# A change to a kernel

A Trainium2 kernel in raw Bass for eight cores. Each change is traced through the code before it is run; then its result is given, and at the end why.

## The inputs

From the reference program:

~~~python
kernel_name = 'mk_prb_d1_jaxref_1024_0112c8'
def setup_inputs(seed: int = 0):
    np.random.seed(seed)
    _w = jnp.asarray
    def _L0_attn_setup():
        import jax, jax.numpy as jnp
        import numpy as np
        B, T = (4, 2048)
        D_MODEL = 1024
        N_HEADS = 8
        HEAD_DIM = 256
        KV_LRANK = 64
        def _orthogonalize_per_head(w):
            chunks = w.reshape(N_HEADS, HEAD_DIM, D_MODEL)
            def ns(m):
                A = m @ m.T
                Bm = 1.5 * jnp.eye(HEAD_DIM, dtype=m.dtype) - 0.5 * A
                return Bm @ m
            return jax.vmap(ns)(chunks).reshape(w.shape)
        key = jax.random.key(seed)
        ks = jax.random.split(key, 6)
        def lin(k, out_dim, in_dim):
            bound = 1.0 / np.sqrt(in_dim)
            return jax.random.uniform(k, (out_dim, in_dim), jnp.float32, -bound, bound)
        Wq = _orthogonalize_per_head(lin(ks[0], N_HEADS * HEAD_DIM, D_MODEL))
        return {'x': jax.random.normal(ks[1], (B, T, D_MODEL), jnp.float32), 'Wq': Wq, 'Wkv_down': lin(ks[2], KV_LRANK, D_MODEL), 'Wk_up': lin(ks[3], N_HEADS * HEAD_DIM, KV_LRANK), 'Wv_up': lin(ks[4], N_HEADS * HEAD_DIM, KV_LRANK), 'Wo': lin(ks[5], D_MODEL, N_HEADS * HEAD_DIM)}
    _L0_attn_in = _L0_attn_setup()
    def _L0_ffn_setup():
        import jax, jax.numpy as jnp
        import numpy as np
        BLOCK = 16
        _GRID = jnp.array([0.0, 0.5, 1.0, 1.5, 2.0, 3.0, 4.0, 6.0], dtype=jnp.float32)
        _MID = jnp.array([0.25, 0.75, 1.25, 1.75, 2.5, 3.5, 5.0], dtype=jnp.float32)
        def fp4_quant_dequant(x):
            shape = x.shape
            xb = x.reshape(shape[:-1] + (shape[-1] // BLOCK, BLOCK))
            scale = jnp.max(jnp.abs(xb), axis=-1, keepdims=True) / 6.0
            scale = jnp.maximum(scale, jnp.float32(1e-12))
            xn = xb / scale
            idx = jnp.searchsorted(_MID, jnp.abs(xn))
            q = _GRID[idx] * jnp.sign(xn) * scale
            return q.reshape(shape)
        def fp4_linear(x, w):
            xq = fp4_quant_dequant(x)
            wq = fp4_quant_dequant(w)
            return jnp.einsum('bsk,nk->bsn', xq, wq)
        key = jax.random.key(seed)
        k1, k2, k3, k4 = jax.random.split(key, 4)
        H, I = (1024, 2816)
        x = jax.random.normal(k1, (4, 4096, H), dtype=jnp.float32)
        w_gate = jax.random.normal(k2, (I, H), dtype=jnp.float32) * 0.02
        w_up = jax.random.normal(k3, (I, H), dtype=jnp.float32) * 0.02
        w_down = jax.random.normal(k4, (H, I), dtype=jnp.float32) * 0.02
        return {'x': x, 'w_gate': w_gate, 'w_up': w_up, 'w_down': w_down}
    _L0_ffn_in = _L0_ffn_setup()
    _d = {
        "L0_attn_x": _L0_attn_in["x"],
        "L0_attn_Wq": _L0_attn_in["Wq"],
        "L0_attn_Wkv_down": _L0_attn_in["Wkv_down"],
        "L0_attn_Wk_up": _L0_attn_in["Wk_up"],
        "L0_attn_Wv_up": _L0_attn_in["Wv_up"],
        "L0_attn_Wo": _L0_attn_in["Wo"],
        "L0_ffn_w_gate": _L0_ffn_in["w_gate"],
        "L0_ffn_w_up": _L0_ffn_in["w_up"],
        "L0_ffn_w_down": _L0_ffn_in["w_down"],
    }
    _x0 = _d["L0_attn_x"]
    _d["L0_attn_x"] = jax.random.normal(jax.random.fold_in(jax.random.key(seed), 1), (4, 4096, 1024), dtype=_x0.dtype)
    del _x0
    return _d
~~~

## The kernel

This version passes the check below. Parts that the changes do not touch are left out, as marked.

~~~python
import numpy as np
import contextlib
import concourse.bass as bass
import concourse.mybir as mybir
from concourse.bass_utils import run_bass_kernel_spmd
F32 = mybir.dt.float32
BF16 = mybir.dt.bfloat16
AF = mybir.ActivationFunctionType
ALU = mybir.AluOpType
AX = mybir.AxisListType
D = 1024
TC = 2048
TB = 4096
NH, HD = 8, 256
DQ = NH * HD
LR = 64
IF = 2816
KC = D // 128
SCALE = 1.0 / 16.0
BOUND2 = (SCALE * 1.02) ** 2
GRID = 2.0 ** 19
SIX = 6.0 * GRID
KADD = 12.5 * 2.0 ** 38
SHRINK = 1.0 - 2.0 ** -22
HCH = [(0, 512), (512, 512), (1024, 512), (1536, 512), (2048, 512), (2560, 256)]
HGR = [(0, 1024), (1024, 1024), (2048, 768)]
ORD = [0, 1, 2, 3, 4, 5, 6, 7, 8, 9, 10, 11, 12, 13, 14, 15]
VO_AT = {4: 0, 5: 1, 6: 2, 7: 3}
LOADS = [("x", 0), ("x", 1), ("x", 2), ("x", 3), ("w", 0), ("w", 1), ("x", 4), ("x", 5), ("w", 2), ("w", 3),
         ("x", 6), ("x", 7), ("w", 4), ("w", 5), ("w", 6), ("w", 7)] + [("x", p) for p in range(8, 16)]
LOAD_OF = {v: m for m, v in enumerate(LOADS)}
JOBS = """T0 T1 K0 T2 T3 W0 K1 Q00 T4 Q01 T5 K2 W1 Q02 Q10 T6 Q11 Q12 T7 W2 K3 Q20 Q03 Q13 W3 Q21 T8 Q22 Q23 T9
          Q30 T10 K4 Q31 T11 Q32 T12 K5 Q33 T13 T14 K6 K7 T15 K8""".split()
KCH = [(512 * c, 512) for c in range(7)] + [(3584, 256), (3840, 256)]
KBANK = [6, 7, 6, 7, 6, 7, 6, 7, 7]
KLAST = [0, 1, 2, 3, 4, 5, 6, 8]
QGROUPS = [["Q00"], ["Q01"], ["Q02", "Q10"], ["Q11"], ["Q12", "Q20"], ["Q03", "Q13", "Q21"], ["Q22"],
           ["Q23", "Q30"], ["Q31"], ["Q32"], ["Q33"]]
QGROUP_OF = {q: g for g, qs in enumerate(QGROUPS) for q in qs}
UNITS = [("g", i, 0, D) for i in range(22)] + [("u", i, 0, D) for i in range(22)]
K_GU = len(UNITS)
UNITS += [("x", t, 0, D) for t in ORD[:2]]
K_D = len(UNITS)
UNITS += [("d", i, c0, cl) for i in range(8) for c0, cl in HGR]
KF = len(UNITS)
for _i in range(16):
    if _i >= 1 and _i + 1 < 16:
        UNITS.append(("x", ORD[_i + 1], 0, D))
    UNITS += [("h", _i, c0, cl) for c0, cl in HGR]
NU = len(UNITS)
UNIT_OF = {u[:3]: k for k, u in enumerate(UNITS)}
EARLY = UNIT_OF[("h", 1, 0)]
EVENTS = [(it, c) for it in range(16) for c in range(32)]
NE = len(EVENTS)
def mains_before(job):
    return sum({"K": 1, "Q": 1, "W": 2}.get(b[0], 0) for b in JOBS[:JOBS.index(job)])
def norms_before(job):
    return sum(1 for b in JOBS[:JOBS.index(job)] if b[0] in "KQ")
def norms_of(job):
    return norms_before(job) + 1
def att_units(it):
    return range(KF * it // 16, KF * (it + 1) // 16)
def loads_before(k):
    return sum(1 for m in range(k % 3, k, 3) if UNITS[m][0] != "h")
def tokens_upto(k):
    return sum(1 for m in range(k + 1) if UNITS[m][0] == "x")
def at_once(k):
    return k == NU - 1 or (UNITS[k][:1] == ("h",) and UNITS[k][2] == HGR[2][0] and UNITS[k + 1][0] == "h")
class Count:
    def __init__(self):
        self.n = 0
    def up(self):
        self.n += 1
        return self.n
def build_program():
    nc = bass.Bass("TRN2", target_bir_lowering=False, dynamic_dma_scratch_size=8192)
    x_tok = nc.dram_tensor("x_tok", [16, 128, 2, D], F32, kind="ExternalInput").ap()
    Wq = nc.dram_tensor("Wq", [8, 128, 2, D], F32, kind="ExternalInput").ap()
    WkvT2 = nc.dram_tensor("WkvT2", [128, KC * 2 * LR], F32, kind="ExternalInput").ap()
    Wku = nc.dram_tensor("Wku", [128, 16 * LR], F32, kind="ExternalInput").ap()
    Wvu = nc.dram_tensor("Wvu", [128, 16 * LR], F32, kind="ExternalInput").ap()
    WoT = nc.dram_tensor("WoT", [4, 128, 4, D], F32, kind="ExternalInput").ap()
    Wg = nc.dram_tensor("Wg", [IF, D], F32, kind="ExternalInput").ap()
    Wu = nc.dram_tensor("Wu", [IF, D], F32, kind="ExternalInput").ap()
    Wd = nc.dram_tensor("Wd", [D, IF], F32, kind="ExternalInput").ap()
    constD = nc.dram_tensor("constD", [128, 168], F32, kind="ExternalInput").ap()
    o_out = nc.dram_tensor("o_out", [TC, D], F32, kind="ExternalOutput").ap()
    xq_scr = nc.dram_tensor("xq_scr", [TC, D], BF16, kind="Internal").ap()
    sums_scr = nc.dram_tensor("sums_scr", [16, 1024], F32, kind="Internal").ap()
    rcp_scr = nc.dram_tensor("rcp_scr", [16, 1024], F32, kind="Internal").ap()
    es = contextlib.ExitStack()
    def sem(name):
        return es.enter_context(nc.semaphore(name))
    def sems(name, n):
        return [sem(f"{name}{i}") for i in range(n)]
    def at(name, shape, dt, off):
        return nc.alloc_sbuf_tensor_at(name, shape, dt, offset=off)
    R0 = 8448
    WgT = at("WgT", [128, KC, IF], BF16, R0)
    WuT = at("WuT", [128, KC, IF], BF16, R0 + 45056)
    xnT = at("xnT", [128, KC, TB], BF16, R0)
    R1 = R0 + 90112
    xr = [at(f"xr{i}", [128, 2, D], F32, R0 + 65536 + 8192 * i if i < 3 else R1 + 8192 * (i - 3)) for i in range(7)]
    WdT = at("WdT", [128, 22, D], BF16, R1)
    WoB = at("WoB", [128, 16, D], BF16, R1)
# ... lines 106 to 111 left out
    latN = at("latN", [128, 32 * 128], BF16, R2 + 8192)
    hqT = [at(f"hqT{i}", [128, 22, 128], BF16, R2 + 5632 * i) for i in range(2)]
    gs = [at(f"gs{i}", [128, 512], F32, R2 + 11264 + 2048 * i) for i in range(2)]
    R3 = R2 + 16640
    qT = at("qT", [128, 4, TC], BF16, R3)
    Wvo = at("Wvo", [128, 4, D], BF16, R3 + 16384)
    R4 = R3 + 26624
    Wq_b = [at("Wq_b0", [128, 4, D], BF16, R3 + 16384), at("Wq_b1", [128, 4, D], BF16, R3 + 59392 + 1472)]
    win = [at(f"win{i}", [128, D], F32, R4 + 4096 * i) for i in range(3)]
    Mb = [at("Mb0", [128, D], BF16, R4 + 12288), at("Mb1", [128, D], BF16, R3 + 24576)]
    wqo = [at(f"wqo{i}", [128, D], BF16, R4 + 14336 + 2048 * i) for i in range(2)]
    P = [at(f"P{i}", [128, D], BF16, R4 + 18432 + 2048 * i) for i in range(4)]
    xnb = [at(f"xnb{i}", [128, D], BF16, R4 + 18432 + 2048 * i) for i in range(4)]
    xo = [at(f"xo{i}", [128, D], F32, R4 + 18432 + 4096 * i) for i in range(2)]
    sraw = at("sraw", [128, 512], F32, R4 + 26624)
    hqo = wqo + [at("hqo2", [128, D], BF16, R4 + 28672)]
    st = [at(f"st{i}", [128, 2, 2, 6], F32, R4 + 26624 + 96 * i) for i in range(2)]
    mv = at("mv", [128, 32, 2], F32, R4 + 26816)
    sd = at("sd", [128, 32], F32, R4 + 27072)
    km = at("km", [128, 8], F32, R4 + 27200)
    qm = at("qm", [128, 11], F32, R4 + 27424)
    kmx = at("kmx", [128, 1], F32, R4 + 27264)
    qmx = at("qmx", [128, 1], F32, R4 + 27296)
    b2 = at("b2", [128, 1], F32, R4 + 27328)
    bs = at("bs", [128, 1], F32, R4 + 27360)
    diag = at("diag", [128, 8], F32, R4 + 27392)
    rbc = at("rbc", [128, 512], F32, R4 + 28672)
    sq = [at(f"sq{i}", [128, 512], BF16, R4 + 28672 + 1024 * i) for i in range(2)]
    xqT = [at(f"xqT{i}", [128, KC, 128], BF16, R4 + (30720, 26624)[i]) for i in range(2)]
    const = at("const", [128, 168], F32, R4 + 30720)
    ident = at("ident", [128, 128], BF16, R4 + 31392)
    sel = at("sel", [128, 32], BF16, R4 + 31648)
    selk = at("selk", [128, 128], BF16, R4 + 31712)
    ones = at("ones", [128, 128], F32, R4 + 31968)
    R5 = R4 + 32768
    powr = at("powr", [128, 4], F32, R5)
    negB = at("negB", [128, 4], F32, R5 + 32)
    rstd = at("rstd", [128, 32], F32, R5 + 64)
    nmr = at("nmr", [128, 32], F32, R5 + 192)
    bm2 = at("bm2", [128, 64, 2], F32, R5 + 320)
    bmgs = [at(f"bmg{i}", [128, 64], F32, (R5 + 832, R5 + 1088, R5 + 1536)[i]) for i in range(3)]
    rcp = at("rcp", [128, 64], F32, R2 + 16384)
    rs = at("rs", [128, 2, 8], F32, R5 + 1344)
    rrs = at("rrs", [128, 2, 8], F32, R5 + 1408)
    ps = es.enter_context(nc.psum_tensor("ps", [128, 8, 512], F32))
    psT = ps.bitcast(BF16)
    d_const, d_wkv, d_wku, d_wvu = [sem(n) for n in ("d_const", "d_wkv", "d_wku", "d_wvu")]
    d_x = sems("d_x", 7)
    d_xl, d_sl = sem("d_xl"), sem("d_sl")
    d_latn = sems("d_latn", 8)
    s_cast, s_wcast, s_qmax, s_kmax = [sem(n) for n in ("cast", "wcast", "qmax", "kmax")]
    d_woj = sems("d_woj", 4)
    d_win = sems("d_win", 3)
    d_qo = sems("d_qo", 2)
    d_ho = sems("d_ho", 3)
    d_sum, d_rs, d_rcp, d_rbc = [sem(n) for n in ("d_sum", "d_rs", "d_rcp", "d_rbc")]
    d_xqT = sems("d_xqT", 2)
    d_xo = sems("d_xo", 2)
    d_st = sems("d_st", 2)
    s_prep, s_con, s_mv, s_sd, s_nm, s_rs, s_apply, s_tr, s_trev = [
        sem(n) for n in ("prep", "con", "mv", "sd", "nm", "rs", "apply", "tr", "trev")]
    s_main, s_mainev, s_wab, s_wabev, s_sq, s_nrm = [
        sem(n) for n in ("main", "mainev", "wab", "wabev", "sq", "nrm")]
    s_b2, s_bs, s_diag, s_bb, s_negb = [sem(n) for n in ("b2", "bs", "diag", "bb", "negb")]
    s_sco, s_exp, s_av, s_sev, s_rec, s_ctx, s_vo, s_voev = [
        sem(n) for n in ("sco", "exp", "av", "sev", "rec", "ctx", "vo", "voev")]
    s_dv, s_w, s_mp, s_ma, s_q, s_f, s_xn = [sem(n) for n in ("dv", "w", "mp", "ma", "q", "f", "xn")]
    s_bm, s_cl = sem("bm"), sem("cl")
    s_gu, s_sil, s_h, s_dn, s_out = [sem(n) for n in ("gu", "sil", "h", "dn", "out")]
    def tokens(t):
        return x_tok[t // 2, :, t % 2, :]
    def pair_landed(p):
        m = LOAD_OF[("x", p)]
        return d_x[m % 7], 16 * (m // 7 + 1)
    def unit_rows(k):
        kind, i, c0, cl = UNITS[k]
        if kind == "x":
            return tokens(i)
        return {"g": Wg, "u": Wu, "d": Wd}[kind][i * 128:(i + 1) * 128, c0:c0 + cl]
    def out_of(k):
        if k < KF:
            return wqo[k % 2], d_qo[k % 2], 16 * (k // 2)
        return hqo[(k - KF) % 3], d_ho[(k - KF) % 3], 16 * ((k - KF) // 3)
    def bmg(k):
        return bmgs[k % 3]
    N_MAIN = 9 + 16 + 8
    with nc.Block() as blk:
        @blk.sync
        def _(e):
            def load_part(m):
                kind, i = LOADS[m]
                if m >= 7:
                    before, b = LOADS[m - 7]
                    if before == "w":
                        e.wait_ge(s_cast, b + 1)
                    else:
                        e.wait_ge(s_apply, 2 * b + 2)
                if kind == "w":
                    e.dma_start(out=xr[m % 7][:, :, :], in_=Wq[i]).then_inc(d_x[m % 7], 16)
                elif i < 15:
                    e.dma_start(out=xr[m % 7][:, :, :], in_=x_tok[i]).then_inc(d_x[m % 7], 16)
                else:
                    e.dma_start(out=xr[m % 7][:, 0, :], in_=tokens(30)).then_inc(d_x[m % 7], 16)
                    e.dma_start(out=xr[m % 7][:, 1, :], in_=tokens(31)).then_inc(d_xl, 16)
            def load(k):
                if k > 2:
                    e.wait_ge(s_q, k - 2)
                e.dma_start(out=win[k % 3][:, 0:UNITS[k][3]], in_=unit_rows(k)).then_inc(d_win[k % 3], 16)
            def put(k):
                kind, i, c0, cl = UNITS[k]
                e.wait_ge(s_f, k + 1)
                buf, done, _ = out_of(k)
                if kind == "x":
                    e.dma_start(out=xq_scr[i * 128:(i + 1) * 128, :], in_=buf[:, :]).then_inc(done, 16)
                    return
                if kind == "g":
                    dst = WgT[:, :, i * 128:(i + 1) * 128]
                elif kind == "u":
                    dst = WuT[:, :, i * 128:(i + 1) * 128]
                elif kind == "d":
                    dst = WdT[:, c0 // 128:(c0 + cl) // 128, i * 128:(i + 1) * 128]
                else:
                    dst = hqT[i % 2][:, c0 // 128:(c0 + cl) // 128, :]
                e.dma_start(out=dst, in_=buf[:, 0:cl], transpose=True).then_inc(done, 16)
            def lat_transpose(c):
                e.wait_ge(s_mainev, mains_before(f"K{KLAST[c]}") + 1)
                e.dma_start(out=latN[:, c * 512:(c + 1) * 512].rearrange("p (k m) -> p k m", m=128)[:, :, 64:128],
                            in_=latT2[0:64, c * 512:(c + 1) * 512], transpose=True).then_inc(d_latn[c], 16)
            def load_xqT(i):
                t = ORD[i]
                _, done, before = out_of(UNIT_OF[("x", t, 0)])
                e.wait_ge(done, before + 16)
                e.dma_start(out=xqT[i % 2][:, :, :], in_=xq_scr[t * 128:(t + 1) * 128, :], transpose=True).then_inc(d_xqT[i % 2], 16)
            e.dma_start(out=const[:], in_=constD).then_inc(d_const, 16)
            for m in range(len(LOADS)):
                load_part(m)
# ... lines 248 to 278 left out
                put(k)
                if kind == "x":
                    e.wait_ge(s_gu, 6 * (ORD.index(i) - 1))
                    load_xqT(ORD.index(i))
            e.wait_ge(s_out, 17)
            e.dma_start(out=o_out[ORD[15] * 128:(ORD[15] + 1) * 128, 512:1024], in_=xo[1][:, 512:1024]).then_inc(d_sl, 16)
            e.wait_ge(d_sl, 16)
        @blk.gpsimd
        def _(e):
            e.memset(powr[:, 0:2], -0.5).then_inc(s_prep, 1)
            e.memset(powr[:, 2:4], 0.5).then_inc(s_prep, 1)
            e.memset(ones[:], 1.0).then_inc(s_prep, 1)
            e.memset(selk[:], 0.5).then_inc(s_prep, 1)
            e.memset(bm2[:, :, 1], 6e-12).then_inc(s_prep, 1)
            e.memset(latN[:].rearrange("p (k m) -> p k m", m=128)[:, :, 0:64], 1.0).then_inc(s_prep, 1)
            def rescale(k):
                F = UNITS[k][3]
                NB = F // 16
                dst, done, before = out_of(k)
                e.wait_ge(s_q, k + 1)
                if before:
                    e.wait_ge(done, before)
                e.tensor_tensor(out=dst[:, 0:F].rearrange("p (b w) -> p b w", w=16),
                                in0=Mb[k % 2][:, 0:F].rearrange("p (b w) -> p b w", w=16),
                                in1=bmg(k)[:, 0:NB].unsqueeze(2).broadcast_to([128, NB, 16]),
                                op=ALU.mult).then_inc(s_f, 1)
            def normal(k, src):
                c = UNITS[k][1]
                e.tensor_scalar(out=win[k % 3][:, :], in0=src, scalar1=nmr[:, c:c + 1], scalar2=rstd[:, c:c + 1],
                                op0=ALU.add, op1=ALU.mult).then_inc(s_xn, 1)
            e.wait_ge(s_prep, 6)
            def inverse_deviation(n, c0, cl):
                c = slice(c0, c0 + cl)
                e.wait_ge(s_mv, c0 + cl)
                e.tensor_scalar(out=sd[:, c], in0=mv[:, c, 1], scalar1=1e-5, scalar2=1.0, op0=ALU.add,
                                op1=ALU.mult).then_inc(s_sd, 1)
                e.wait_ge(s_sd, n + 1)
                e.tensor_tensor(out=rstd[:, c], in0=sd[:, c], in1=powr[:, 0:cl], op=ALU.pow).then_inc(s_rs, 1)
                e.wait_ge(s_rs, n + 1)
            def apply(t):
                if t >= 4:
                    e.wait_ge(s_tr, t - 3)
                e.tensor_scalar(out=xnb[t % 4][:, :], in0=xr[LOAD_OF[("x", t // 2)] % 7][:, t % 2, :],
                                scalar1=mv[:, t, 0:1], scalar2=rstd[:, t:t + 1], op0=ALU.subtract,
                                op1=ALU.mult).then_inc(s_apply, 1)
            for p in range(15):
                inverse_deviation(p, 2 * p, 2)
                apply(2 * p)
                apply(2 * p + 1)
            for t in (30, 31):
                inverse_deviation(t - 15, t, 1)
                apply(t)
            e.tensor_scalar(out=nmr[:, :], in0=mv[:, :, 0], scalar1=-1.0, scalar2=1.0, op0=ALU.mult,
                            op1=ALU.mult).then_inc(s_nm, 1)
            e.wait_ge(s_nm, 1)
            e.wait_ge(s_b2, 1)
            e.tensor_tensor(out=bs[:, :], in0=b2[:, :], in1=powr[:, 2:3], op=ALU.pow).then_inc(s_bs, 1)
            def load_wo(n):
                j, h = n // 2, 2 * (n % 2)
                e.dma_start(out=WoB[:, 4 * j + h:4 * j + h + 2, :], in_=WoT[j, :, h:h + 2, :]).then_inc(d_woj[j], 16)
            def sums_out(it):
                e.wait_ge(s_sev, it + 1)
                for a in range(2):
                    e.dma_start(out=sums_scr[it:it + 1, a * 512:(a + 1) * 512],
                                in_=sraw[64 * a:64 * a + 1, :]).then_inc(d_sum, 16)
            def sums_spread(it):
                e.wait_ge(d_sum, 32 * (it + 1))
                e.dma_start(out=rs[:, it % 2, :],
                            in_=sums_scr[it:it + 1, :].rearrange("o (p f) -> (o p) f", p=128)).then_inc(d_rs, 16)
            def inverse_out(it):
                e.wait_ge(s_rec, it + 1)
                e.dma_start(out=rcp_scr[it:it + 1, :].rearrange("o (p f) -> (o p) f", p=128),
                            in_=rrs[:, it % 2, :]).then_inc(d_rcp, 16)
            def inverse_spread(it):
                e.wait_ge(d_rcp, 16 * (it + 1))
                if it >= 1:
                    e.wait_ge(s_ctx, it)
                e.dma_start(out=rbc[0:64, :], in_=rcp_scr[it:it + 1, 0:512].broadcast_to([64, 512])).then_inc(d_rbc, 16)
                e.dma_start(out=rbc[64:128, :], in_=rcp_scr[it:it + 1, 512:1024].broadcast_to([64, 512])).then_inc(d_rbc, 16)
            def square(k):
                cl = UNITS[k][3]
                e.wait_ge(s_w, k + 1)
                if k >= 2:
                    e.wait_ge(s_f, k - 1)
                e.tensor_tensor(out=Mb[k % 2][:, 0:cl], in0=win[k % 3][:, 0:cl], in1=win[k % 3][:, 0:cl],
                                op=ALU.mult).then_inc(s_mp, 1)
            def clamp(k):
                NB = UNITS[k][3] // 16
                if k >= 3:
                    e.wait_ge(s_f, k - 2)
                e.wait_ge(s_bm, k)
                e.tensor_scalar(out=bmg(k)[:, 0:NB], in0=bm2[:, 0:NB, 0], scalar1=6e-12, scalar2=1.0, op0=ALU.max,
                                op1=ALU.mult).then_inc(s_cl, 1)
            PIECES = {(0, 0): 0, (0, 1): 1, (0, 2): 2, (0, 3): 3, (1, 2): 4, (1, 3): 5, (2, 2): 6, (2, 3): 7}
            e.wait_ge(s_main, N_MAIN)
# ... lines 374 to 392 left out
            sums_spread(15)
            inverse_out(15)
            inverse_spread(15)
            e.wait_ge(s_av, 512)
            def load_xo(i):
                if i >= 2:
                    e.wait_ge(d_st[i % 2], 16 * (i // 2))
                e.dma_start(out=xo[i % 2][:, :], in_=tokens(ORD[i])).then_inc(d_xo[i % 2], 16)
            def store(i):
                t = ORD[i]
                e.wait_ge(s_out, i + 1)
                e.dma_start(out=o_out[t * 128:(t + 1) * 128, :], in_=xo[i % 2][:, :]).then_inc(d_st[i % 2], 16)
            load_xo(0)
            load_xo(1)
            for k in (KF - 2, KF - 1):
                e.wait_ge(out_of(k)[1], out_of(k)[2] + 16)
            for k in range(KF, NU):
                kind, i, c0, _ = UNITS[k]
                if k == KF + 2:
                    e.wait_ge(s_ctx, 16)
                if not at_once(k):
                    e.wait_ge(s_w, k + 2)
                rescale(k)
                if kind == "h" and c0 == 0 and i >= 2:
                    store(i - 2)
                if kind == "h" and c0 == HGR[1][0] and i >= 2:
                    load_xo(i)
                if kind == "h" and c0 == 0 and k + 3 < NU and UNITS[k + 3][0] == "x":
                    e.wait_ge(d_win[k % 3], 16 * (loads_before(k + 3) + 1))
                    normal(k + 3, win[k % 3][:, :])
            store(14)
            e.wait_ge(s_out, 16)
            e.dma_start(out=o_out[ORD[15] * 128:(ORD[15] + 1) * 128, 0:512], in_=xo[1][:, 0:512]).then_inc(d_st[1], 16)
            e.wait_ge(d_st[0], 128)
            e.wait_ge(d_st[1], 128)
        @blk.tensor
        def _(e):
            def transposes(p):
                for t in (2 * p, 2 * p + 1):
                    e.wait_ge(s_apply, t + 1)
                    if t >= 2:
                        e.wait_ge(s_trev, t - 1)
                    for c in range(KC):
                        mm = e.transpose(psT[:, 2 + t % 2, c * 128:(c + 1) * 128],
                                         xnb[t % 4][:, c * 128:(c + 1) * 128], ident[:, :])
                    mm.then_inc(s_tr, 1)
            def norm(job):
                r = norms_before(job)
                e.wait_ge(s_sq, r + 1)
                if job[0] == "K":
                    ci = int(job[1:])
                    if 2 <= ci < 8:
                        e.wait_ge(s_kmax, ci - 1)
                    c0, cl = KCH[ci]
                    s0 = c0 % 512
                    e.matmul(ps[:, KBANK[ci], s0:s0 + cl], selk[:, :], sq[r % 2][:, 0:cl],
                             start=True, stop=True).then_inc(s_nrm, 1)
                else:
                    j, g = int(job[1]), QGROUP_OF[job]
                    if g >= 2:
                        e.wait_ge(s_qmax, g - 1)
                    e.matmul(ps[32 * j:32 * j + 32, 4 + g % 2, :], sel[:, :], sq[r % 2][:, :],
                             start=True, stop=True).then_inc(s_nrm, 1)
            def main(job, w, c0, cl):
                n = mains_before(job)
                if n >= 2:
                    e.wait_ge(s_mainev, n - 1)
                for kc in range(KC):
                    mm = e.matmul(ps[:, n % 2, 0:cl], w(kc), xnT[:, kc, c0:c0 + cl],
                                  start=(kc == 0), stop=(kc == KC - 1))
                mm.then_inc(s_main, 1)
            def wab(job):
                n, j = mains_before(job), int(job[1])
                if j == 0:
                    e.wait_ge(s_wcast, 2)
                e.wait_ge(s_cast, 2 * j + 2)
                for half in range(2):
                    if n + half >= 2:
                        e.wait_ge(s_mainev, n + half - 1)
# ... lines 472 to 479 left out
                    mm.then_inc(s_main, 1)
            e.wait_ge(s_prep, 6)
            e.wait_ge(s_con, 4)
            def keep_running(n):
                for _ in range(n):
                    e.matmul(ps[:, 7, 0:128], selk[:, :], ident[:, :], start=True, stop=True)
            IDLE = {"T0": 64, "T1": 16, "K0": 16}
            last = None
            for job in JOBS:
# ... lines 489 to 491 left out
                if job[0] == "K":
                    ci = int(job[1:])
                    c0, cl = KCH[ci]
                    if ci == 0:
                        e.wait_ge(s_wcast, 1)
                    e.wait_ge(s_trev, (c0 + cl) // 128)
                    main(job, lambda kc: Wkv_b[:, kc * 128:(kc + 1) * 128], c0, cl)
                if job[0] == "W":
                    wab(job)
                if job[0] == "Q":
                    j, qc = int(job[1]), int(job[2])
                    e.wait_ge(s_mainev, mains_before(f"W{j}") + 2)
                    e.wait_ge(s_trev, 4 * qc + 4)
                    main(job, lambda kc: Wab[:, j, kc, :], 512 * qc, 512)
                if last is not None:
                    norm(last)
                last = job if job[0] in "KQ" else None
            norm(last)
            def scores(ev):
                it, c = EVENTS[ev]
                qc, j = it // 4, it % 4
                for a in range(2):
                    r = slice(64 * a, 64 * a + 64)
                    mm = e.matmul(ps[:, 2 * (ev % 2) + a, :], latT2[r, c * 128:(c + 1) * 128],
                                  qT[r, j, qc * 512:(qc + 1) * 512], start=True, stop=True)
                mm.then_inc(s_sco, 1)
            def wvo(it, n, m):
                j, b = VO_AT[it], 4 + 2 * ((it + 1) % 2)
                if n == 0 and m == 0:
                    e.wait_ge(d_wvu, 16)
                    e.wait_ge(d_woj[j], 32)
                    e.wait_ge(s_ctx, it)
                for h in range(2):
                    hc = (2 * j + h) * 2 + m
                    mm = e.matmul(ps[h * 64:(h + 1) * 64, b + n, :], Wvu_b[:, hc, :],
                                  WoB[:, hc, n * 512:(n + 1) * 512], start=(m == 0), stop=(m == 1))
                if n == 1 and m == 1:
                    mm.then_inc(s_vo, 1)
# ... lines 530 to 611 left out
            for k in (K_GU - 2, K_GU - 1):
                e.wait_ge(out_of(k)[1], out_of(k)[2] + 16)
            for t in range(16):
                gate_up(t)
                if t == 1:
                    for k in (KF - 2, KF - 1):
                        e.wait_ge(out_of(k)[1], out_of(k)[2] + 16)
                if t >= 1:
                    down(t - 1)
            last_down()
        @blk.scalar
        def _(e):
            e.preload_act_table(AF.Exp)
            def evict_t(p):
                for t in (2 * p, 2 * p + 1):
                    e.wait_ge(s_tr, t + 1)
                    e.activation(out=xnT[:, :, t * 128:(t + 1) * 128],
                                 in_=psT[:, 2 + t % 2, :].rearrange("p (c n) -> p c n", c=KC),
                                 func=AF.Identity).then_inc(s_trev, 1)
            def evict_main(job, dst, cl):
                n, r = mains_before(job), norms_before(job)
                src = ps[:, n % 2, 0:cl]
                e.wait_ge(s_main, n + 1)
                if r >= 2:
                    e.wait_ge(s_nrm, r - 1)
                e.activation(out=sq[r % 2][:, 0:cl], in_=src, func=AF.Square).then_inc(s_sq, 1)
                e.activation(out=dst, in_=src, func=AF.Identity).then_inc(s_mainev, 1)
            def evict_wab(job):
                n, j = mains_before(job), int(job[1])
                for half in range(2):
                    e.wait_ge(s_main, n + half + 1)
                    e.activation(out=Wab[:, j, 4 * half:4 * half + 4, :].rearrange("p k m -> p (k m)"),
                                 in_=ps[:, (n + half) % 2, :], func=AF.Identity).then_inc(s_mainev, 1)
            def square(k):
                cl = UNITS[k][3]
                e.wait_ge(s_w, k + 1)
                if k >= 2:
                    e.wait_ge(s_f, k - 1)
                e.activation(out=Mb[k % 2][:, 0:cl], in_=win[k % 3][:, 0:cl], func=AF.Square).then_inc(s_ma, 1)
            for job in JOBS:
                if job[0] == "T":
                    evict_t(int(job[1:]))
                if job == "T0":
                    e.wait_ge(d_wkv, 16)
                    e.activation(out=Wkv_b[:, :], in_=win[1][:, :], func=AF.Identity).then_inc(s_wcast, 1)
                    e.wait_ge(d_wku, 16)
                    e.activation(out=Wku_b[:, :], in_=win[2][:, :], func=AF.Identity).then_inc(s_wcast, 1)
                if job[0] == "K":
                    c0, cl = KCH[int(job[1:])]
                    evict_main(job, latT2[:, c0:c0 + cl], cl)
                if job[0] == "W":
                    evict_wab(job)
                if job[0] == "Q":
                    j, qc = int(job[1]), int(job[2])
                    evict_main(job, qT[:, j, qc * 512:(qc + 1) * 512], 512)
            e.wait_ge(s_negb, 1)
            for ev in range(NE):
                src = ps[:, 2 * (ev % 2):2 * (ev % 2) + 2, :]
                it, c = EVENTS[ev]
                g = 32 * it + c
                if g >= 4:
                    e.wait_ge(s_av, g - 3)
                e.wait_ge(s_sco, ev + 1)
                j = it % 4
                e.activation(out=P[g % 4][:, :].rearrange("p (c n) -> p c n", c=2), in_=src, func=AF.Exp,
                             bias=negB[:, j:j + 1], scale=SCALE).then_inc(s_exp, 1)
            e.preload_act_table(AF.Silu)
            def silu(i, g):
                for ci in (2 * g, 2 * g + 1):
                    cg, cl = 6 * i + ci, HCH[ci][1]
                    e.wait_ge(s_gu, cg + 1)
                    if cg >= 2:
                        e.wait_ge(s_h, cg - 1)
                    e.activation(out=gs[cg % 2][:, 0:cl], in_=ps[:, 2 * (cg % 3), 0:cl], func=AF.Silu).then_inc(s_sil, 1)
            for i in range(16):
                k1 = UNIT_OF[("h", i, 0)]
                if k1 == EARLY:
                    silu(i, 0)
                if UNITS[k1 - 1][0] == "x":
                    square(k1 - 1)
# ... lines 692 to 699 left out
        def _(v):
            dv = Count()
            def blocks(k):
                F = UNITS[k][3]
                return win[k % 3][:, 0:F].rearrange("p (b w) -> p b w", w=16)
            def block_max(k):
                NB = UNITS[k][3] // 16
                v.tensor_reduce(out=bm2[:, 0:NB, 0], in_=blocks(k), axis=AX.X, op=ALU.max,
                                apply_absolute_value=True).then_inc(s_dv, 1)
                if k >= 3:
                    v.wait_ge(s_f, k - 2)
                v.wait_ge(s_dv, dv.up())
                v.tensor_reduce(out=bmg(k)[:, 0:NB], in_=bm2[:, 0:NB, :], axis=AX.X, op=ALU.max).then_inc(s_dv, 1)
                v.wait_ge(s_dv, dv.up())
                v.reciprocal(rcp[:, 0:NB], bmg(k)[:, 0:NB]).then_inc(s_dv, 1)
                return dv.up()
            def unit_max(k):
                v.tensor_reduce(out=bm2[:, 0:UNITS[k][3] // 16, 0], in_=blocks(k), axis=AX.X, op=ALU.max,
                                apply_absolute_value=True).then_inc(s_bm, 1)
            def inverse(k):
                NB = UNITS[k][3] // 16
                v.wait_ge(s_cl, k)
                v.reciprocal(rcp[:, 0:NB], bmg(k)[:, 0:NB]).then_inc(s_dv, 1)
                return dv.up()
            def to_unit(k, ready):
                NB = UNITS[k][3] // 16
                v.wait_ge(s_dv, ready)
                v.scalar_tensor_tensor(out=blocks(k), in0=blocks(k), scalar=-SHRINK * SIX,
                                       in1=rcp[:, 0:NB].unsqueeze(2).broadcast_to([128, NB, 16]),
                                       op0=ALU.mult, op1=ALU.mult).then_inc(s_w, 1)
            def to_grid_up(k):
                F = UNITS[k][3]
                if k < KF:
                    v.wait_ge(s_mp, k + 1)
                else:
                    v.wait_ge(s_ma, k - KF + 1)
                v.scalar_tensor_tensor(out=win[k % 3][:, 0:F], in0=Mb[k % 2][:, 0:F], scalar=KADD,
                                       in1=win[k % 3][:, 0:F], op0=ALU.add, op1=ALU.add).then_inc(s_dv, 1)
                return dv.up()
            def to_grid_down(k, up):
                F = UNITS[k][3]
                v.wait_ge(s_dv, up)
                v.scalar_tensor_tensor(out=Mb[k % 2][:, 0:F], in0=Mb[k % 2][:, 0:F], scalar=KADD,
                                       in1=win[k % 3][:, 0:F], op0=ALU.add, op1=ALU.subtract).then_inc(s_q, 1)
            def to_grid(k):
                to_grid_down(k, to_grid_up(k))
            def from_grid(k):
                F = UNITS[k][3]
                NB = F // 16
                dst, done, before = out_of(k)
                v.wait_ge(s_q, k + 1)
                if before:
                    v.wait_ge(done, before)
                v.scalar_tensor_tensor(out=dst[:, 0:F].rearrange("p (b w) -> p b w", w=16),
                                       in0=Mb[k % 2][:, 0:F].rearrange("p (b w) -> p b w", w=16),
                                       scalar=1.0 if UNITS[k][0] == "x" else 1.0 / (SIX * SIX),
                                       in1=bmg(k)[:, 0:NB].unsqueeze(2).broadcast_to([128, NB, 16]),
                                       op0=ALU.mult, op1=ALU.mult).then_inc(s_f, 1)
            def key_norms(c):
                v.wait_ge(s_nrm, norms_of(f"K{KLAST[c]}"))
                v.tensor_reduce(out=km[:, c:c + 1], in_=ps[:, 6 + c % 2, :], axis=AX.X, op=ALU.max).then_inc(s_kmax, 1)
            def query_norms(g):
                v.wait_ge(s_nrm, norms_of(QGROUPS[g][-1]))
                v.tensor_reduce(out=qm[:, g:g + 1], in_=ps[:, 4 + g % 2, :], axis=AX.X, op=ALU.max).then_inc(s_qmax, 1)
            def statistics(n, p, tiles):
                for a in tiles:
                    for hf in range(2):
                        v.bn_stats(out=st[n % 2][:, a, hf, :],
                                   in_=xr[LOAD_OF[("x", p)] % 7][:, a, hf * 512:(hf + 1) * 512]).then_inc(s_dv, 1)
                        dv.up()
                v.wait_ge(s_dv, dv.n)
                for a in tiles:
                    v.bn_aggr(out=mv[:, 2 * p + a, :], in_=st[n % 2][:, a, :, :]).then_inc(s_mv, 1)
            def pair(p):
                v.wait_ge(*pair_landed(p))
                v.wait_ge(s_dv, dv.n)
                if p >= 2:
                    v.wait_ge(s_mv, 2 * p - 2)
                statistics(p, p, (0, 1))
            def cast(j):
                for h in (2 * j, 2 * j + 1):
                    m = LOAD_OF[("w", h)]
                    v.wait_ge(d_x[m % 7], 16 * (m // 7 + 1))
                    if j >= 2:
                        v.wait_ge(s_main, mains_before(f"W{j - 2}") + 2)
                    v.tensor_copy(out=Wq_b[j % 2][:, 2 * (h % 2):2 * (h % 2) + 2, :], in_=xr[m % 7][:, :, :]).then_inc(s_cast, 1)
            v.wait_ge(s_prep, 6)
            v.wait_ge(d_const, 16)
            v.tensor_copy(out=ident[:, :], in_=const[:, 8:136]).then_inc(s_con, 1)
            v.tensor_copy(out=sel[:, :], in_=const[:, 136:168]).then_inc(s_con, 1)
            v.memset(ps[:, 4, :], 0.0).then_inc(s_con, 1)
            v.memset(ps[:, 5, :], 0.0).then_inc(s_con, 1)
            pair(0)
            pair(1)
# ... lines 794 to 823 left out
            v.wait_ge(s_dv, dv.n)
            v.wait_ge(s_mv, 28)
            statistics(15, 15, (0,))
            v.wait_ge(d_xl, 16)
            v.wait_ge(s_mv, 30)
            statistics(16, 15, (1,))
            key_norms(4)
# ... lines 831 to 844 left out
            v.tensor_scalar(out=b2[:, :], in0=qmx[:, :], scalar1=kmx[:, 0:1], scalar2=BOUND2,
                            op0=ALU.mult, op1=ALU.mult).then_inc(s_b2, 1)
            v.wait_ge(s_bs, 1)
            v.tensor_scalar(out=diag[:, :], in0=const[:, 0:8], scalar1=bs[:, 0:1], scalar2=-1.0,
                            op0=ALU.mult, op1=ALU.mult).then_inc(s_diag, 1)
            v.wait_ge(s_bb, 1)
            v.tensor_reduce(out=negB[:, :], in_=ps[:, 6, 0:8].rearrange("p (j a) -> p j a", a=2), axis=AX.X,
                            op=ALU.min).then_inc(s_negb, 1)
            def sums_evict(it):
                v.wait_ge(s_av, 32 * (it + 1))
                if it >= 1:
                    v.wait_ge(d_sum, 32 * it)
                v.tensor_copy(out=sraw[:, :], in_=ps[:, 5 + 2 * (it % 2), :]).then_inc(s_sev, 1)
            def recip(it):
                v.wait_ge(d_rs, 16 * (it + 1))
                v.reciprocal(rrs[:, it % 2, :], rs[:, it % 2, :]).then_inc(s_rec, 1)
            def context_evict(it):
                qc, j = it // 4, it % 4
                v.wait_ge(d_rbc, 32 * (it + 1))
                v.tensor_tensor(out=qT[:, j, qc * 512:(qc + 1) * 512], in0=ps[:, 4 + 2 * (it % 2), :], in1=rbc[:, :],
                                op=ALU.mult).then_inc(s_ctx, 1)
            def wvo_evict(j):
                v.wait_ge(s_vo, j + 1)
                v.tensor_copy(out=Wvo[:, j, :].rearrange("p (c n) -> p c n", c=2),
                              in_=ps[:, 6 - 2 * (j % 2):8 - 2 * (j % 2), :]).then_inc(s_voev, 1)
# ... lines 870 to 896 left out
            def add(i):
                v.wait_ge(s_dn, i + 1)
                v.wait_ge(d_xo[i % 2], 16 * (i // 2 + 1))
                v.tensor_tensor(out=xo[i % 2][:, :].rearrange("p (c n) -> p c n", c=2),
                                in0=xo[i % 2][:, :].rearrange("p (c n) -> p c n", c=2), in1=ps[:, 6:8, :],
                                op=ALU.add).then_inc(s_out, 1)
            def products(k):
                _, i, g0, _ = UNITS[k]
                for ci in (g0 // 512, g0 // 512 + 1):
                    cg = 6 * i + ci
                    c0, cl = HCH[ci]
                    v.wait_ge(s_sil, cg + 1)
                    v.tensor_tensor(out=win[k % 3][:, c0 - g0:c0 - g0 + cl], in0=gs[cg % 2][:, 0:cl],
                                    in1=ps[:, 2 * (cg % 3) + 1, 0:cl], op=ALU.mult).then_inc(s_h, 1)
            for k in range(KF, NU):
                kind, i, g0, _ = UNITS[k]
                if kind == "x":
                    if k + 1 == EARLY:
                        products(EARLY)
                    v.wait_ge(s_xn, tokens_upto(k))
                else:
                    if k != EARLY:
                        products(k)
# ... lines 920 to 938 left out
    es.close()
    return nc
def make_inputs(inputs):
    x = np.asarray(inputs["L0_attn_x"], np.float32)
# ... lines 943 to 956 left out
    def rows(w, n):
        return np.ascontiguousarray(w.reshape(-1, n, 128, w.shape[1]).transpose(0, 2, 1, 3))
    shared = dict(
        Wq=rows(Wq, 2), WkvT2=rows(np.concatenate([Wkv.T, Wkv.T], 1), 8).reshape(128, -1),
# ... lines 961 to 964 left out
    for c in range(8):
# ... lines 966 to 970 left out
        in_maps.append(m)
    return in_maps
def kernel(**inputs):
    in_maps = make_inputs(inputs)
    nc = build_program()
    res = run_bass_kernel_spmd(nc, in_maps, core_ids=list(range(8)))
    out = np.empty((4, TB, D), np.float32)
    for c in range(8):
        b, hf = c // 2, c % 2
        out[b, hf * TC:(hf + 1) * TC] = np.asarray(res.results[c]["o_out"], np.float32)
    return out
~~~

## The check

Each version is built for the chip and then run in the instruction-level simulator with its race detector on. The run must end, and the outputs must be finite and agree with the reference within bounds. A version can fail by a data race, a semaphore race, a deadlock, NaN or inf, wrong values, a read of memory that it has not written, or a refusal by the build. The simulator fills memory that was never written with NaN and refuses most reads of bytes that still belong to an earlier tile.

## Change 1, to the kernel above

~~~diff
--- before.py
+++ after.py
@@ -31,6 +31,7 @@
 LOAD_OF = {v: m for m, v in enumerate(LOADS)}
 JOBS = """T0 T1 K0 T2 T3 W0 K1 Q00 T4 Q01 T5 K2 W1 Q02 Q10 T6 Q11 Q12 T7 W2 K3 Q20 Q03 Q13 W3 Q21 T8 Q22 Q23 T9
           Q30 T10 K4 Q31 T11 Q32 T12 K5 Q33 T13 T14 K6 K7 T15 K8""".split()
+SPLIT = 4
 KCH = [(512 * c, 512) for c in range(7)] + [(3584, 256), (3840, 256)]
 KBANK = [6, 7, 6, 7, 6, 7, 6, 7, 7]
 KLAST = [0, 1, 2, 3, 4, 5, 6, 8]
@@ -148,6 +149,7 @@
     negB = at("negB", [128, 4], F32, R5 + 32)
     rstd = at("rstd", [128, 32], F32, R5 + 64)
     nmr = at("nmr", [128, 32], F32, R5 + 192)
+    shift = at("shift", [128, 8], F32, R4 + 27456 + 32)
     bm2 = at("bm2", [128, 64, 2], F32, R5 + 320)
     bmgs = [at(f"bmg{i}", [128, 64], F32, (R5 + 832, R5 + 1088, R5 + 1536)[i]) for i in range(3)]
     rcp = at("rcp", [128, 64], F32, R2 + 16384)
@@ -168,8 +170,9 @@
     d_xqT = sems("d_xqT", 2)
     d_xo = sems("d_xo", 2)
     d_st = sems("d_st", 2)
-    s_prep, s_con, s_mv, s_sd, s_nm, s_rs, s_apply, s_tr, s_trev = [
-        sem(n) for n in ("prep", "con", "mv", "sd", "nm", "rs", "apply", "tr", "trev")]
+    s_prep, s_con, s_mv, s_sd, s_nm, s_rs, s_sh, s_tr, s_trev = [
+        sem(n) for n in ("prep", "con", "mv", "sd", "nm", "rs", "sh", "tr", "trev")]
+    s_ap = sems("ap", 2)
     s_main, s_mainev, s_wab, s_wabev, s_sq, s_nrm = [
         sem(n) for n in ("main", "mainev", "wab", "wabev", "sq", "nrm")]
     s_b2, s_bs, s_diag, s_bb, s_negb = [sem(n) for n in ("b2", "bs", "diag", "bb", "negb")]
@@ -205,7 +208,8 @@
                     if before == "w":
                         e.wait_ge(s_cast, b + 1)
                     else:
-                        e.wait_ge(s_apply, 2 * b + 2)
+                        for a in range(2):
+                            e.wait_ge(s_ap[a], b + 1)
                 if kind == "w":
                     e.dma_start(out=xr[m % 7][:, :, :], in_=Wq[i]).then_inc(d_x[m % 7], 16)
                 elif i < 15:
@@ -315,22 +319,31 @@
                 e.wait_ge(s_sd, n + 1)
                 e.tensor_tensor(out=rstd[:, c], in0=sd[:, c], in1=powr[:, 0:cl], op=ALU.pow).then_inc(s_rs, 1)
                 e.wait_ge(s_rs, n + 1)
+            def shifts(p):
+                c = slice(2 * p, 2 * p + 2)
+                e.tensor_scalar(out=nmr[:, c], in0=mv[:, c, 0], scalar1=-1.0, scalar2=1.0, op0=ALU.mult,
+                                op1=ALU.mult).then_inc(s_nm, 1)
+                e.wait_ge(s_nm, p + 1)
+                e.tensor_tensor(out=shift[:, c], in0=nmr[:, c], in1=rstd[:, c], op=ALU.mult).then_inc(s_sh, 1)
             def apply(t):
                 if t >= 4:
                     e.wait_ge(s_tr, t - 3)
                 e.tensor_scalar(out=xnb[t % 4][:, :], in0=xr[LOAD_OF[("x", t // 2)] % 7][:, t % 2, :],
                                 scalar1=mv[:, t, 0:1], scalar2=rstd[:, t:t + 1], op0=ALU.subtract,
-                                op1=ALU.mult).then_inc(s_apply, 1)
+                                op1=ALU.mult).then_inc(s_ap[t % 2], 1)
             for p in range(15):
                 inverse_deviation(p, 2 * p, 2)
+                if p < SPLIT:
+                    shifts(p)
                 apply(2 * p)
-                apply(2 * p + 1)
+                if p >= SPLIT:
+                    apply(2 * p + 1)
             for t in (30, 31):
                 inverse_deviation(t - 15, t, 1)
                 apply(t)
             e.tensor_scalar(out=nmr[:, :], in0=mv[:, :, 0], scalar1=-1.0, scalar2=1.0, op0=ALU.mult,
                             op1=ALU.mult).then_inc(s_nm, 1)
-            e.wait_ge(s_nm, 1)
+            e.wait_ge(s_nm, SPLIT + 1)
             e.wait_ge(s_b2, 1)
             e.tensor_tensor(out=bs[:, :], in0=b2[:, :], in1=powr[:, 2:3], op=ALU.pow).then_inc(s_bs, 1)
             def load_wo(n):
@@ -429,7 +442,7 @@
         def _(e):
             def transposes(p):
                 for t in (2 * p, 2 * p + 1):
-                    e.wait_ge(s_apply, t + 1)
+                    e.wait_ge(s_ap[t % 2], t // 2 + 1)
                     if t >= 2:
                         e.wait_ge(s_trev, t - 1)
                     for c in range(KC):
@@ -648,7 +661,20 @@
                 if k >= 2:
                     e.wait_ge(s_f, k - 1)
                 e.activation(out=Mb[k % 2][:, 0:cl], in_=win[k % 3][:, 0:cl], func=AF.Square).then_inc(s_ma, 1)
+            def apply_odd(p):
+                t = 2 * p + 1
+                if t >= 4:
+                    e.wait_ge(s_tr, t - 3)
+                e.wait_ge(s_sh, p + 1)
+                e.activation(out=xnb[t % 4][:, :], in_=xr[LOAD_OF[("x", p)] % 7][:, 1, :], func=AF.Identity,
+                             bias=shift[:, t:t + 1], scale=rstd[:, t:t + 1]).then_inc(s_ap[1], 1)
+            apply_odd(0)
+            apply_odd(1)
             for job in JOBS:
+                if job == "K0":
+                    apply_odd(2)
+                if job == "T3":
+                    apply_odd(3)
                 if job[0] == "T":
                     evict_t(int(job[1:]))
                 if job == "T0":
~~~

### Trace

1. The diff in order.
- `SPLIT = 4`: a constant for the first four pairs.
- `shift`: new SBUF tile [128, 8] F32 at R4 + 27488.
- `s_apply` goes; `s_sh` and the two semaphores `s_ap[0]`, `s_ap[1]` come.
- sync `load_part`: waits for both `s_ap[a] >= b + 1` in place of `s_apply >= 2b + 2`.
- gpsimd: `shifts(p)` for p < 4 writes `nmr` and `shift`; odd tiles of p < 4 leave gpsimd; `apply(t)` increments `s_ap[t % 2]`; the last `s_nm` wait becomes 5.
- tensor `transposes`: waits `s_ap[t % 2] >= t // 2 + 1`.
- scalar: `apply_odd(0..3)` writes `xnb` for tiles 1, 3, 5, 7 and increments `s_ap[1]`; calls stand before the job loop, before K0 and before T3.

2. Space for `shift`. It covers R4 + 27488 to 27520. `qm` starts at 27424 and holds 11 floats, so it ends at 27468; `diag` ends at 27424. `sraw` (26624 to 28672) and `xqT[1]` (26624 to 28672) cover these bytes, but `sums_evict` writes `sraw` after the projection phase, and the scalar reads of `shift` lie behind `s_ap[1]`, the transposes and `s_tr`. `xqT[1]` is later still. The few tensors among the left-out allocation lines are not seen. No overlap in the same phase appears.

3. Operands of `apply_odd`. An ACTIVATE computes `func(scale * in + bias)`, with [128,1] pointers allowed, as the Trainium skill's ScalarE page on activation LUTs states. Identity with scale `rstd` and bias `-mean * rstd` equals `(x - mean) * rstd`. Column t of `shift` reaches 7 at most, inside 8 columns. Values agree.

4. Are the inputs ready on scalar? `s_sh >= p + 1` comes from `shift[:, c] = nmr * rstd`. Before it gpsimd has waited `s_rs >= n + 1` and `s_nm >= p + 1`; before that `s_mv >= 2p + 2`, which vector gives after `pair_landed(p)`. So `xr`, `rstd` and `shift` are ordered before the read. This closes.

5. `nmr` is written again in whole after the loop. The shift for p = 3 read columns 6 and 7. Its `s_sh` is seen by scalar, whose `s_ap[1]` leads to a transpose and `s_tr`; gpsimd's `apply(31)` waits `s_tr >= 28`. The rewrite is therefore behind that read, provided the `s_ap[1]` wait means what it says. Increments of `s_nm` are 4 + 1 = 5, matching `SPLIT + 1`.

6. Can the new scalar placement hang? `apply_odd(0)` needs `s_sh` 1 and `apply_odd(1)` needs 2, which gpsimd reaches after `apply(0)`, with no `s_tr` wait. T0 and T1 then have tiles 0 to 3. `apply_odd(2)`, t = 5, needs `s_tr >= 2` and `s_sh >= 3`; the first is met by T0. K0 needs only T0 and T1. T2 gets tile 4 from gpsimd (`s_tr >= 1`) and tile 5 from scalar. `apply_odd(3)`, t = 7, needs `s_tr >= 4`, met by T1, and `s_sh >= 4`; gpsimd is at p = 3 after `apply(4)`. No cycle shows.

7. Who increments `s_ap[1]`? Scalar, for tiles 1, 3, 5, 7, and gpsimd from `apply(9)` on (p = 4). Two engines share one counter. The consumer of tile 7 waits `s_ap[1] >= 4`. Can the increment of tile 9 be among those four while tile 7 is still open?
- gpsimd before tile 9: `apply(9)` waits `s_tr >= 9 - 3 = 6`, that is, tiles 0 to 5 transposed. Transposing tile 5 required `s_ap[1] >= 3`. Nothing there requires tile 7.
- `apply(8)` waits `s_tr >= 5`. `inverse_deviation(4)` waits `s_mv >= 10`, `s_sd >= 5`, `s_rs >= 5`. gpsimd never waits on `s_ap`.
- `apply(6)` is gpsimd's own tile and adds to `s_ap[0]`.
- scalar before tile 7: `apply_odd(3)` follows `evict_t(2)`, which waits `s_tr >= 5` and then `s_tr >= 6`. It therefore cannot start before `s_tr` is 6, the same value that releases `apply(9)`.

8. With numbers: after tile 5 is transposed, `s_tr` = 6 and `s_ap[1]` = 3. Scalar still has the Identity of tile 5 to run, then the ACTIVATE for tile 7. gpsimd may at that moment run `apply(9)`, into `xnb[1]`, and raise `s_ap[1]` to 4. The tensor engine, at tile 7, waits `s_ap[1] >= 4` and `s_trev >= 6`, and may then read `xnb[3]`. The `s_trev` value comes from the eviction of tile 5, the ACTIVATE in front of `apply_odd(3)`, so it says nothing about tile 7. The wait can be met by either increment.

9. Could vector's order for `s_mv >= 10` close this? Statistics of pair 4 need x4, `LOADS[6]`, which has no slot wait, since `load_part` waits only for m >= 7. The calls after `pair(1)` are left out, so a wait that puts pair 4 behind scalar's tile 7 is not excluded; `cast(0)`, `cast(1)` and `pair(4)` hold no such wait. `key_norms(0)` would rest on the squaring of K0, which precedes T2's eviction and so also precedes `apply_odd(3)`. Only a reduction for K1 or later placed before pair 4 would order them, and T4 follows shortly after Q00 in `JOBS`. The printed lines give no ordering.

10. Sync's side: for m = 12, `LOADS[5]` is a weight; for m = 10, `LOADS[3]` is x3, so the wait is both `s_ap` >= 4 before `xr[3]` is refilled. The same confusion would let x6 land in `xr[3]` while scalar still reads tile 7. It is the same fault on a second consumer. For b = 2 or less, `s_ap[1] >= 3` is scalar's alone, since `apply(9)` already requires tile 5 transposed.

11. Later trips: for t = 11, `apply` waits `s_tr >= 8`, so tile 7 is nominally done, and from there only gpsimd adds. `s_ap[0]` has one engine throughout. The overlap is thus confined to the fourth and fifth increments.

12. Weighing. Layout, arithmetic, initial ordering and progress close. What stays open is `s_ap[1]`: scalar's fourth increment and gpsimd's first are unordered, with a wait for 4 on two engines. The data race on `xnb[3]` or `xr[3]` follows from that wait being satisfied wrongly, so the semaphore fault is met first. The forecast is a semaphore race, with the left-out vector order as the remaining chance.

Verdict before the run: it fails with a semaphore race (chance of passing: 9 in 100).

### Result

The version failed with a semaphore race.

~~~text
SemaphoreRace: Pool (I-746) increments semaphore 157:ap1 from 4 to 5 and is not ordered after SP (I-144)'s wait for it >= 4, which can be met by Activation (I-8924) (incremented it to 4) and also by this update: on hardware the wait may pass after either.
~~~

## Trying a fix

Steps 7 and 10 found it: SP's wait for ap1 >= 4 guards x3, but Pool's increment, 4 to 5 here, is unordered with Activation's fourth. Each engine needs its own counter; Pool's odd tiles join `s_ap[0]`, which also mends the wait in `transposes`.

~~~diff
--- before.py
+++ after.py
@@ -174,4 +174,8 @@
         sem(n) for n in ("prep", "con", "mv", "sd", "nm", "rs", "sh", "tr", "trev")]
     s_ap = sems("ap", 2)
+    def applied(t):
+        if t >= 2 * SPLIT:
+            return s_ap[0], t + 1 - SPLIT
+        return s_ap[t % 2], t // 2 + 1
     s_main, s_mainev, s_wab, s_wabev, s_sq, s_nrm = [
         sem(n) for n in ("main", "mainev", "wab", "wabev", "sq", "nrm")]
@@ -210,5 +214,5 @@
                     else:
                         for a in range(2):
-                            e.wait_ge(s_ap[a], b + 1)
+                            e.wait_ge(*applied(2 * b + a))
                 if kind == "w":
                     e.dma_start(out=xr[m % 7][:, :, :], in_=Wq[i]).then_inc(d_x[m % 7], 16)
@@ -331,5 +335,5 @@
                 e.tensor_scalar(out=xnb[t % 4][:, :], in0=xr[LOAD_OF[("x", t // 2)] % 7][:, t % 2, :],
                                 scalar1=mv[:, t, 0:1], scalar2=rstd[:, t:t + 1], op0=ALU.subtract,
-                                op1=ALU.mult).then_inc(s_ap[t % 2], 1)
+                                op1=ALU.mult).then_inc(applied(t)[0], 1)
             for p in range(15):
                 inverse_deviation(p, 2 * p, 2)
@@ -443,5 +447,5 @@
             def transposes(p):
                 for t in (2 * p, 2 * p + 1):
-                    e.wait_ge(s_ap[t % 2], t // 2 + 1)
+                    e.wait_ge(*applied(t))
                     if t >= 2:
                         e.wait_ge(s_trev, t - 1)
~~~

`s_ap[1]` now ends at 4, all from Activation. `s_ap[0]` is Pool's alone: tiles 0, 2, 4, 6 give 1 to 4, tile 8 gives 5, tile 9 gives 6, tile 31 gives 28, as `applied` returns. No semaphore or byte is added, and no engine waits for more than its tiles. The remaining risk is an overlap of `shift` with a left-out allocation, or a later fault that the early stop hid; both seem small. Chance of passing: 90 in 100.

The patched version passed the check.

The run confirms that with `s_ap[1]` raised by Activation alone and `s_ap[0]` by Pool alone, both consumers' waits pass and no fault was hidden behind the first; the patched version was not run on a chip. The patch cures the fault. It gives up nothing: `apply_odd` and `SPLIT` stay, and Pool's tiles keep their program order. No other printed place needs mending. A counter for each engine is one way and not a necessity, as the try has it: a shared counter is also safe where the other engine's increment is ordered after the wait or after the increments that the wait counted.

## Why change 1 failed

The rule, from how the race detector treats a wait for at least a count: an increment that the wait did not count is safe when it is ordered after the wait, or after the increments that the wait counted. Pool's first increment of `s_ap[1]` was ordered after neither.

The original `s_apply` was safe because Pool alone raised it, in tile order, so a later tile's increment always followed the ones that a wait counted.

By the code a chip could be harmed too: if Pool is first, x6 may overwrite `xr[3]` while tile 7 is being read, or `xnb[3]` may be transposed before it is written (not run).

The trace in hindsight. The forecast was right, by the right cause. Step 7 decided it, and step 10 found the wait that the message names; step 8 worked the Tensor wait for tile 7, which the message does not name.

Step 9 rested on left-out vector lines, and the result settles that doubt: nothing there supplies the missing order. Step 2 also left unseen allocation lines open; the patched version keeps `shift` at the same place and passes.

Step 11 confined the overlap too narrowly. `apply(11)` waits for `s_tr` >= 8, but the transpose of tile 7 that gives this count may itself have started on Pool's increment for tile 9, so by the printed waits Pool's increment for tile 11 can also come before Activation's fourth. The order is firm only from `apply(13)`: it waits for `s_tr` >= 10, and the transpose of tile 8 waits for `s_trev` >= 7, an eviction that follows `apply_odd(3)` on Activation.

To carry over. When part of a loop's work moves to another engine, list every engine that increments each completion semaphore. For each wait, check that every increment it does not count is ordered after the wait or after the increments that it counts.
